# A change to a kernel

A Trainium2 kernel in Tile. Each change is traced through the code before it is run; then its result is given, and at the end why.

## The inputs

From the reference program:

~~~python
kernel_name = 'mk_sandwich_d1_jaxref_r4_343e3b'
_drawn_inputs = setup_inputs
def setup_inputs(seed: int=0):
    np.random.seed(seed)
    _w = jnp.asarray
    def _L0_attn_setup():
        import jax, jax.numpy as jnp
        import numpy as np
        H = 16
        G = 4
        THETA = 10000.0
        def _rope(x, cos, sin):
            x0 = x[..., ::2]
            x1 = x[..., 1::2]
            r0 = x0 * cos - x1 * sin
            r1 = x0 * sin + x1 * cos
            return jnp.stack([r0, r1], axis=-1).reshape(x.shape)
        key = jax.random.key(seed)
        ks = jax.random.split(key, 5)
        B, S, D = (2, 512, 256)
        return {'x': jax.random.normal(ks[0], (B, S, D), jnp.float32), 'Wq': jax.random.normal(ks[1], (D, D), jnp.float32) * 0.02, 'Wk': jax.random.normal(ks[2], (D, D // G), jnp.float32) * 0.02, 'Wv': jax.random.normal(ks[3], (D, D // G), jnp.float32) * 0.02, 'Wo': jax.random.normal(ks[4], (D, D), jnp.float32) * 0.02}
    _L0_attn_in = _L0_attn_setup()
    def _L0_ffn_setup():
        import jax, jax.numpy as jnp
        import numpy as np
        THRESH_FACTOR = 0.7
        def ternary_quantize(w):
            delta = THRESH_FACTOR * jnp.mean(jnp.abs(w))
            return jnp.where(w > delta, 1.0, jnp.where(w < -delta, -1.0, 0.0)).astype(w.dtype)
        key = jax.random.key(seed)
        k1, k2, k3 = jax.random.split(key, 3)
        B, S, D_IN, D_OUT = (8, 1024, 256, 256)
        inp = {'input': jax.random.normal(k1, (B, S, D_IN), dtype=jnp.float32), 'weight': jax.random.normal(k2, (D_OUT, D_IN), dtype=jnp.float32) * (1.0 / np.sqrt(D_IN)), 'alpha': jnp.ones((1,), dtype=jnp.float32), 'bias': jax.random.normal(k3, (D_OUT,), dtype=jnp.float32) * (1.0 / np.sqrt(D_IN))}
        return inp
    _L0_ffn_in = _L0_ffn_setup()
    _d = {'L0_attn_x': _L0_attn_in['x'], 'L0_attn_Wq': _L0_attn_in['Wq'], 'L0_attn_Wk': _L0_attn_in['Wk'], 'L0_attn_Wv': _L0_attn_in['Wv'], 'L0_attn_Wo': _L0_attn_in['Wo'], 'L0_ffn_weight': _L0_ffn_in['weight'], 'L0_ffn_alpha': _L0_ffn_in['alpha'], 'L0_ffn_bias': _L0_ffn_in['bias']}
    _x0 = _d['L0_attn_x']
    _d['L0_attn_x'] = jax.random.normal(jax.random.fold_in(jax.random.key(seed), 1), (8, 1024, 256), dtype=_x0.dtype)
    del _x0
    return _d
def setup_inputs(seed=0):
    import zlib
    import numpy as np
    out = dict(_drawn_inputs(seed))
    spreads = {}
    factors = {'L0_attn_Wq': 3.738, 'L0_attn_Wk': 3.697, 'L0_ffn_bias': 8.0}
    for name, (base, spread) in spreads.items():
        noise = np.random.default_rng([zlib.crc32(name.encode()), seed]).standard_normal(out[name].shape)
        drawn = base * np.exp(spread * noise) if base else spread * noise
        out[name] = jnp.asarray(drawn.astype(out[name].dtype))
    for name, factor in factors.items():
        out[name] = (out[name] * factor).astype(out[name].dtype)
    return out
~~~

## The kernel

This version passes the check below. Parts that the changes do not touch are left out, as marked.

~~~python
from contextlib import ExitStack
import concourse.bass as bass
import concourse.tile as tile
from concourse import mybir
from concourse.masks import make_identity
from concourse._compat import with_exitstack
F32 = mybir.dt.float32
F32R = mybir.dt.float32r
AF = mybir.ActivationFunctionType
ALU = mybir.AluOpType
AX = mybir.AxisListType
PSUM = bass.MemoryType.PSUM
DRAM = bass.MemoryType.DRAM
P = 128
H = 16
HKV = 4
G = H // HKV
HD = 16
UT = 4
UQ = UT * P
# ... lines 21 to 23 left out
def kernel_body(
    ctx: ExitStack,
# ... lines 26 to 41 left out
):
    nc = tc.nc
    B, S, D = x.shape
    DK = HKV * HD
    ROT = D + DK
    QKV = ROT + DK
    ND = D // P
    NK = S // P
    UPB = S // UQ
    NU = B * UPB
# ... lines 52 to 69 stand in the diff
        t = xp.tile([P, UT, D], F32, tag=tag, name=f"{tag}_{u}", bufs=bufs)
        src = x[b, half * UQ : (half + 1) * UQ, :].rearrange("(t p) d -> p t d", p=P)
        for ts in (slice(0, 2), slice(2, 4)) if u == 0 else (slice(0, 4),):
            nc.sync.dma_start(out=t[:, ts, :], in_=src[:, ts, :])
        return t
    x_sb = {0: load_x(0, "x", 2)}
# ... lines 76 to 83 left out
    nc.scalar.copy(ident_r, ident)
    wqkv = tailp.tile([P, ND, QKV], F32, tag="hl0", name="wqkv")
    for src, lo, n in ((w_q, 0, D), (w_k, D, DK), (w_v, ROT, DK)):
# ... lines 87 to 90 left out
    cos_k_sb = const.tile([P, NK, DK // 2], F32, name="cos_k_sb")
    sin_k_sb = const.tile([P, NK, DK], F32, name="sin_k_sb")
    nc.sync.dma_start(out=cos_k_sb, in_=cos_k)
    nc.sync.dma_start(out=sin_k_sb, in_=sin_k)
    fill_d = dram.tile([2, 32 * P], F32, tag="fill", name="fill_d", bufs=1)
    for half in range(UPB):
        tok = slice(half * UQ, (half + 1) * UQ)
        nc.sync.dma_start(out=cos_q_sb[:, tok], in_=cos_q[:, tok])
        nc.sync.dma_start(out=sin_q_sb[:, tok], in_=sin_q[:, tok])
        if half == 0:
            nc.sync.dma_start(out=fill_d.rearrange("i (p c) -> p i c", p=32), in_=fill)
            x_sb[1] = load_x(1, "x", 2)
    cos_kt_sb, sin_kt_sb = (const.tile([P, UPB, P], F32, name=f"{n}_kt_sb") for n in ("cos", "sin"))
    nc.sync.dma_start(out=cos_kt_sb, in_=cos_kt)
    nc.sync.dma_start(out=sin_kt_sb, in_=sin_kt)
    bias_bc = const.tile([P, D], F32, name="bias_bc")
# ... lines 107 to 109 left out
    k_st, v_aug, q_st = [], [], []
    for i in range(2):
        q_st.append(const.tile([P, G, 2, UQ], F32R, name=f"q_st{i}"))
    for i in range(3):
        k_st.append(const.tile([P, 2, S], F32R, name=f"k_st{i}"))
        v_aug.append(const.tile([P, NK, HKV, 32], F32, name=f"v_aug{i}"))
    def fill_rows(st, value, lo, n):
        flat = "p c t -> p (c t)" if len(st.shape) == 3 else "p j c t -> p (j c t)"
        for a in range(2):
            dst = st[64 * a + lo : 64 * a + lo + n].bitcast(F32).rearrange(flat)
            width = dst.shape[1]
            nc.sync.dma_start(
                out=dst, in_=fill_d[value : value + 1, 0:width].to_broadcast([n, width])
            )
    def fill_constant_parts(i):
        if i > 0:
            fill_rows(k_st[i], 1, NROW, 64 - NROW)
        nc.gpsimd.memset(v_aug[i], 1.0)
    def split_hi(eng, hi, src):
        if eng is nc.gpsimd:
            eng.tensor_scalar(hi, src, 1.0, 0.0, ALU.mult, ALU.add)
        else:
            nc.scalar.copy(hi, src)
    def split_lo(eng, lo, src, hi):
        eng.tensor_tensor(lo, src, hi.bitcast(F32), ALU.subtract)
    def split(eng, hi, lo, src, hi_eng=None):
        split_hi(hi_eng or eng, hi, src)
        split_lo(eng, lo, src, hi)
    def parts_of(w, name):
        return [const.tile(list(w.shape), F32R, name=name + l) for l in "hl"]
    def by_pairs(w):
# ... lines 141 to 153 stand in the diff
        ffn["ones"] = work.tile([P, P], F32, tag="qt", name="ones", bufs=1)
        nc.gpsimd.memset(ffn["ones"], 1.0)
        ffn["w"] = tailp.tile([P, ND, D], F32, tag="a0", name="fw")
        nc.sync.dma_start(out=ffn["w"], in_=ffn_w.rearrange("(c p) d -> p c d", p=P))
    def add_up():
        part = ffn["part"] = small.tile([P, 1], F32, tag="part", name="part")
        nc.vector.tensor_reduce(part, ffn["w"], AX.XY, ALU.add, apply_absolute_value=True)
    def threshold():
        tot = psum([P, 1], "tot")
        nc.tensor.matmul(tot, ffn["ones"], ffn["part"], start=True, stop=True)
        delta = ffn["delta"] = small.tile([P, 2], F32, tag="delta", name="delta")
        for i, sign in enumerate((1.0, -1.0)):
            nc.scalar.mul(delta[:, i : i + 1], tot, sign / (D * D))
    def ternarize():
        fw, delta = ffn["w"], ffn["delta"]
        nc.gpsimd.tensor_scalar(delta, delta, THRESH_FACTOR, 0.0, ALU.mult, ALU.add)
        up = ffn["up"] = tailp.tile([P, ND, D], F32, tag="a1", name="up")
        down = tailp.tile([P, ND, D], F32, tag="x10", name="down")
# ... lines 172 to 174 left out
    def transpose_ternary():
        pt = psum([P, ND, D], "pt_w")
        for oc in range(ND):
            for dc in range(ND):
                nc.tensor.transpose(
                    pt[:, dc, oc * P : (oc + 1) * P], ffn["up"][:, oc, dc * P : (dc + 1) * P], ident
                )
        nc.scalar.copy(wt, pt)
    def ln_stats(src):
        n = src.shape[1]
# ... lines 185 to 190 left out
        sc = small.tile([P, 2, 2], F32, tag="lnsc", name="lnsc")[:, :, :n]
        nc.gpsimd.tensor_scalar(sc[:, 1, :], mv[:, :, 1], EPS, 1.0, ALU.add, ALU.mult)
        nc.gpsimd.tensor_tensor(sc[:, 1, :], sc[:, 1, :], mhalf[:, :n], ALU.pow)
        nc.gpsimd.tensor_scalar(sc[:, 0, :], mv[:, :, 0], -1.0, 0.0, ALU.mult, ALU.add)
        return mv, sc
    def ln_apply(eng, dst, src, stats):
        mv, sc = stats
        for t in range(src.shape[1]):
            if eng is nc.scalar:
                eng.activation(dst[:, t, :], src[:, t, :], AF.Identity, bias=sc[:, 0, t : t + 1])
                eng.mul(dst[:, t, :], dst[:, t, :], sc[:, 1, t : t + 1])
                continue
            eng.tensor_scalar(
                dst[:, t, :],
                src[:, t, :],
                sc[:, 0, t : t + 1] if eng is nc.gpsimd else mv[:, t, 0:1],
                sc[:, 1, t : t + 1],
                ALU.add if eng is nc.gpsimd else ALU.subtract,
                ALU.mult,
            )
    def transposed(src, tag, name, copy=nc.scalar.copy):
        pt = psum([P, ND, 2 * P], f"pt_{name}", F32R)
# ... lines 213 to 217 left out
        dst = work.tile([P, ND, 2 * P], F32R, tag=tag, name=name, bufs=2 if tag[0] == "x" else 1)
        copy(dst, pt.bitcast(F32))
        return dst
    TERMS = ((0, 0), (0, 1), (1, 0))
    def chunk(part, c):
        return part[c] if isinstance(part, list) else part[:, c]
    def product(out, left, right, terms=TERMS):
        steps = [(i, j, c) for i, j in terms for c in range(ND)]
        for k, (i, j, c) in enumerate(steps):
            nc.tensor.matmul(
                out,
                chunk(left[i], c),
                chunk(right[j], c),
                start=(k == 0),
                stop=(k == len(steps) - 1),
            )
    def columns(parts, lo, n=P):
        return [part[:, :, lo : lo + n] for part in parts]
# ... lines 236 to 241 left out
    class Project:
        def __init__(self, u, eng):
# ... lines 244 to 252 left out
            else:
                self.xn = [
                    tailp.tile([P, 2, D], F32, tag=f"xn{p}", name=f"xn_{u}_{p}") for p in range(2)
                ]
                self.xs = [
                    [ep.tile([P, 2, D], F32R, tag="e", name=f"xs_{u}_{p}_{l}") for l in range(2)]
                    for p in range(2)
                ]
        def stats(self, p):
            self.sc[p] = ln_stats(x_sb[self.u][:, 2 * p : 2 * p + 2, :])
        def norm(self, p, eng=None):
            src = x_sb[self.u][:, 2 * p : 2 * p + 2, :]
            ln_apply(eng or self.eng, self.xn[p], src, self.sc[p])
# ... lines 266 to 274 left out
        def x(self, p, l):
            self.xt[p, l] = transposed(self.xs[p][l], f"xt{l}", f"xt{l}_{self.u}_{p}")
        def kv(self, p):
            if p == 0:
                self.pkv = psum([P, UQ], f"pkv_{self.u}")
            xt = [self.xt[p, l] for l in range(2)]
            product(self.pkv[:, self.tokens(p)], columns(wqkv_s, D, 2 * DK), xt)
            if p == 1:
                self.kv_t = qkp.tile([P, UQ], F32, tag="kv_t", name=f"kv_t_{self.u}")
                nc.scalar.copy(self.kv_t, self.pkv)
        def v(self):
            lo = 0 if self.u < 2 else DK
            pt = psum([P, UT, P], f"ptv_{self.u}")
            for t in range(UT):
                src = self.kv_t[lo:, t * P : (t + 1) * P]
                nc.tensor.transpose(pt[:, t, lo:], src, ident[lo:, lo:])
            if lo == 0:
                self.k_rot = qkp.tile([P, UT, DK], F32, tag="k_rot", name=f"k_rot_{self.u}")
                nc.scalar.copy(self.k_rot, pt[:, :, :DK])
            if self.u == 0:
                self.split_q(0, (0,))
            nc.scalar.copy(
                v_aug[self.b % 3][:, self.half * UT : (self.half + 1) * UT, :, 0:HD],
                pt[:, :, DK:].rearrange("p t (r d) -> p t r d", d=HD),
            )
        def rotate_k(self):
            eng, ts = self.eng, slice(self.half * UT, (self.half + 1) * UT)
            rot = self.k_rot
            t2 = work.tile([P, UT, DK], F32, tag="t2k", name=f"t2k_{self.u}", bufs=1)
# ... lines 304 to 308 left out
            cos = cos_k_sb[:, ts].unsqueeze(3).to_broadcast([P, UT, DK // 2, 2])
            eng.tensor_tensor(pairs, pairs, cos, ALU.mult)
            eng.tensor_tensor(rot, rot, t2, ALU.add)
        def split_k(self):
            self.k_parts = qkp.tile([P, UT, 2, DK], F32R, tag="k_parts", name=f"ks_{self.u}")
            hi, lo = (self.k_parts[:, :, l] for l in range(2))
            split(self.eng, hi, lo, self.k_rot, nc.scalar)
        def k(self):
            pt = psum([P, UQ], f"ptk_{self.u}", F32R)
            for t in range(UT):
                nc.tensor.transpose(
                    pt[:, t * P : (t + 1) * P],
                    self.k_parts[:, t].rearrange("p l d -> p (l d)"),
                    ident_r,
                )
            self.hl["k"] = ep.tile([P, UQ], F32R, tag="e", name=f"hlk_{self.u}")
# ... lines 325 to 332 stand in the diff
            src = d_k.rearrange("(m e) (g t) -> e g m t", e=2, t=P)
            for e in range(2):
                nc.sync.dma_start(out=self.k_rot[:, e, :], in_=src[e])
        def kt(self):
            rotate(
                self.eng, self.k_rot, cos_kt_sb[:, self.half], sin_kt_sb[:, self.half],
                work.tile([P, 2, P], F32, tag="t2k", name=f"t2k_{self.u}", bufs=1),
            )
            hl = qkp.tile([P, 2, 2, P], F32R, tag="k_parts", name=f"ks_{self.u}")
            split(self.eng, hl[:, 0], hl[:, 1], self.k_rot)
            dk = self.dk = dram.tile([2, DK, UQ], F32, tag="dk", name=f"dk_{self.u}")
            dst = dk.rearrange("l (m e) (g t) -> l e g m t", e=2, t=P)
            for l in range(2):
# ... lines 346 to 358 stand in the diff
            eng = eng or self.eng
            ts = slice(self.half * UQ + 2 * p * P, self.half * UQ + 2 * (p + 1) * P)
            rot = self.q_rot[:, :, self.tokens(p)]
            t2 = work.tile([P, 2, 2 * P], F32, tag="t2", name=f"t2_{self.u}_{p}", bufs=1)
            rotate(eng, rot, cos_q_sb[:, ts], sin_q_sb[:, ts], t2)
        def split_q(self, p, parts=(0, 1), eng=None, hi_eng=None):
            if "q" not in self.hl:
                self.hl["q"] = qkp.tile([P, 2, 2, UQ], F32R, tag="hl", name=f"hlq_{self.u}")
            eng, src = eng or self.eng, self.q_rot[:, :, self.tokens(p)]
            hi, lo = (self.hl["q"][:, l, :, self.tokens(p)] for l in range(2))
            if 0 in parts:
# ... lines 370 to 377 stand in the diff
            dq[self.u] = dram.tile([2, D, UQ], F32, tag="dq", name=f"dq_{self.u}")
            rows = dq[self.u].rearrange("l (b c i e) t -> l c b i (e t)", c=2, e=2, i=HD // 2)
            for l in range(2):
                for c in range(2):
                    src = self.hl["q"][64 * c : 64 * (c + 1), l].rearrange("p e t -> p (e t)")
                    nc.sync.dma_start(out=rows[l, c], in_=src.bitcast(F32))
        def stack_keys(self):
            keys = slice(self.half * UQ, (self.half + 1) * UQ)
            src = self.dk.rearrange("l (r a d) t -> a l d r t", a=2, d=HD)
            for a in range(2):
                for band, l in enumerate((0, 0, 1)):
                    row = 64 * a + HD * band
                    nc.sync.dma_start(
                        out=k_st[self.b % 3][row : row + HD, :, keys].bitcast(F32), in_=src[a, l]
                    )
    def row_pickers():
# ... lines 394 to 398 left out
        half = small.tile([P, P // 2], F32, tag="half", name="half", bufs=1)
        nc.vector.tensor_tensor(half, ident[:, : P // 2], ident[:, P // 2 :], ALU.add)
        eye = half.rearrange("p (a j d) -> p j a d", a=2, j=G)
        for e in range(2):
            for band, l in enumerate((0, 1, 0)):
                rows = sel[:, l, e].rearrange("p j (a b d e) -> p j a b d e", a=2, e=2, d=HD // 2)
                nc.vector.tensor_copy(rows[:, :, :, band, :, e], eye)
        eye = ident.rearrange("p (l r a d) -> p l r a d", l=2, r=2, a=2)
        for band, l in enumerate((0, 0, 1)):
            rows = selk.rearrange("p r (a b d) -> p r a b d", a=2, d=HD)
            nc.vector.tensor_copy(rows[:, :, :, band, :], eye[:, l])
        shift = const.tile([P, 1], F32, name="shift")
        rows = ident.rearrange("p (a d) -> p a d", a=2)[:, :, NROW:]
        nc.vector.tensor_reduce(shift, rows, AX.XY, ALU.add)
        nc.vector.tensor_scalar(shift, shift, -1.0, None, ALU.mult)
        low = const.tile([8 * UT, 1], F32, name="low")
        rows = ident[: 8 * UT, : 8 * UT].rearrange("p (a l x) -> p a l x", a=2, l=2)[:, :, 1]
        nc.vector.tensor_reduce(low, rows, AX.XY, ALU.add)
        nc.vector.tensor_scalar(low, low, -1.0, None, ALU.mult)
        return sel, selk, shift, low
    class PickRows:
        def __init__(self, sels):
            self.sel, self.selk, self.shift = sels[:3]
        def k(self, u, r):
            ps = psum([P, UQ], f"pk_{u}_{r}")
            nc.tensor.matmul(ps, self.selk[:, r], projects[u].hl["k"], start=True, stop=True)
            nc.scalar.activation(
                k_st[0][:, r, u * UQ : (u + 1) * UQ], ps, AF.Identity, bias=self.shift
            )
        def q(self, j, c, p=None):
            tok = slice(0, UQ) if p is None else slice(2 * p * P, 2 * (p + 1) * P)
            ps = psum([P, UQ], f"pqs_{j}_{c}")[:, tok]
            rows = slice(64 * c, 64 * (c + 1))
            for k, (l, e) in enumerate(((0, 0), (0, 1), (1, 0), (1, 1))):
                nc.tensor.matmul(
                    ps,
                    self.sel[rows, l, e, j, :],
                    projects[0].hl["q"][rows, l, e, tok],
                    start=(k == 0),
                    stop=(k == 3),
                )
            copy = nc.vector.tensor_copy if j == p == 0 else nc.scalar.copy
            copy(q_st[0][:, j, c, tok], ps)
# ... lines 442 to 449 left out
        fill_rows(q_st[u % 2], 0, NROW, 64 - NROW if u == 1 else 2)
    mx = {}
    def block_queries(i, r2=slice(None)):
        u, j = divmod(i, G)
        if u < NU - 1:
            return q_st[u % 2][:, j, r2, :]
# ... lines 456 to 495 stand in the diff
        nc.vector.tensor_reduce(m, halves, AX.X, ALU.max)
    def shift_rows(i):
        m = mhl.pop(i)
        pm = psum([8 * UT, P], f"pm_{i}")
        nc.tensor.transpose(pm, m.rearrange("p a l x -> p (a l x)"), ident)
        mh = work.tile([8 * UT, P], F32R, tag="mh", name=f"mh_{i}")
        nc.scalar.copy(mh, pm)
        mhl[i] = pm, mh
    def shift_low(i):
        pm, mh = mhl.pop(i)
        ml = work.tile([8 * UT, P], F32R, tag="ml", name=f"ml_{i}")
        nc.vector.scalar_tensor_tensor(ml, mh.bitcast(F32), sels[3], pm, ALU.mult, ALU.add)
        n = 4 * UT
        for a in range(2):
            row = 64 * a + NROW
            dst = block_queries(i)[row : row + 2].bitcast(F32)
            if len(dst.shape) == 4:
                dst = dst.rearrange("l j c t -> l (j c) t")
            shifts[i] = nc.sync.dma_start(out=dst, in_=ml[n * a : n * a + n, :].bitcast(F32)).ins
    es, av_ps, av_sb, d_av = {}, {}, {}, {}
    def exp_scores(n, r2, a, sc):
        i, kt = divmod(n, NK)
        queries = block_queries(i, r2)
        rows = slice(64 * a, 64 * a + 64)
        nc.tensor.matmul(
            sc if len(queries.shape) == 2 else sc.rearrange("p (j t) -> p j t", j=G),
            k_st[(i // G // UPB) % 3][rows, r2, kt * P : (kt + 1) * P],
            queries[rows],
# ... lines 524 to 538 stand in the diff
        va = v_aug[(i // G // UPB) % 3]
        if first == 0:
            av_ps[0] = ps_av.tile([P, UQ], F32, tag="av", name=f"av_{i}")
        for kt in range(first // UQ, (end - 1) // UQ + 1):
            lo, hi = max(first - kt * UQ, 0), min(end - kt * UQ, UQ)
            for r in (1, 2, 3, 0):
                nc.tensor.matmul(
                    av_ps[0][32 * r : 32 * r + 32, lo:hi],
                    va[:, kt, r, :],
                    es[i * NK + kt, r // 2, r % 2][:, lo:hi],
                    start=(kt == 0 and lo == 0),
                    stop=(kt == NK - 1 and hi == UQ),
                )
    def av_out(i):
        u, j = divmod(i, G)
        a = av_sb[u, j] = avp.tile([P, UQ], F32, tag="avsb", name=f"avsb_{i}")
        if i < NU * G - 1:
            nc.scalar.copy(a, av_ps[0])
        else:
            half = UQ // 2
            nc.scalar.copy(a[:, :half], av_ps[0][:, :half])
            nc.vector.tensor_copy(a[:, half:], av_ps[0][:, half:])
# ... lines 561 to 564 left out
    class Tail:
        width = 2
        def __init__(self, u):
            self.u = u
            self.xr = load_x(u, "xr", 1)
            self.a, self.on, self.hl, self.xt, self.x1, self.sc = {}, {}, {}, {}, {}, {}
        def new(self, what, p):
            shape, dtype = ([P, 2, 2, D], F32R) if what == "hl" else ([P, 2, D], F32)
            return tailp.tile(shape, dtype, tag=f"{what}{p}", name=f"{what}_{self.u}_{p}")
        def eng(self, p):
            return nc.gpsimd
        def copy(self, p):
            return nc.scalar.copy
        def tiles(self, p):
            return slice(self.width * p, self.width * (p + 1))
        def fetch(self):
# ... lines 581 to 587 left out
            self.den = small.tile([P, UQ // 8], F32, tag="den", name=f"den_{self.u}", bufs=1)
# ... lines 589 to 591 left out
        def invert(self):
# ... lines 593 to 603 left out
        def scale(self, c):
            nc.gpsimd.tensor_tensor(self.on[c], self.on[c], self.a[c], ALU.mult)
            self.split(c)
        def heads(self, t):
            tok = slice(t * P, (t + 1) * P)
            return [
                [self.hl[c][:, l].rearrange("p t d -> p (t d)")[:, tok] for c in range(2)]
                for l in range(2)
            ]
        def split(self, p):
            hl = self.hl[p] = self.new("hl", p)
            if self.eng(p) is nc.gpsimd:
                split_hi(nc.gpsimd, hl[:, 0], self.on[p])
            else:
                self.copy(p)(hl[:, 0], self.on[p])
# ... lines 619 to 630 stand in the diff
            self.eng(p).tensor_tensor(x1, x1, self.xr[:, self.tiles(p), :], ALU.add)
        def norm(self, p):
            self.on[p] = self.new("xn", p)
            ln_apply(self.eng(p), self.on[p], self.x1[p], self.sc[p])
        def stats_a(self, p):
            self.sc[p] = ln_stats(self.a[p])
            self.add(p)
        def stats_x(self, p):
            self.sc[p] = ln_stats(self.x1[p])
            self.norm(p)
            self.split(p)
        def stats_f(self, p):
            self.sc[p] = ln_stats(self.a[p])
            self.end(p)
        def ffn(self, p):
            eng = self.eng(p)
            pf = psum([P, self.width, D], f"pf_{self.u}_{p}")
            for t in range(self.width):
                xt = columns([self.xt[p, l] for l in range(2)], t * P)
                product(pf[:, t, :], xt, [wt], ((0, 0), (1, 0)))
            f = self.a[p] = self.new("a", p)
            bias = bias_bc.unsqueeze(1).to_broadcast([P, self.width, D])
            if eng is nc.gpsimd:
                nc.scalar.activation(f, pf, AF.Identity, scale=alpha_bc)
# ... lines 655 to 657 left out
        def end(self, p):
            u, f = self.u, self.a[p]
            ln_apply(self.eng(p), f, f, self.sc[p])
            self.eng(p).tensor_tensor(f, self.x1[p], f, ALU.add)
            b, half = divmod(u, UPB)
            tiles = out[b, half * UQ : (half + 1) * UQ, :].rearrange("(t p) d -> p t d", p=P)
            nc.sync.dma_start(out=tiles[:, self.tiles(p), :], in_=f)
    class LastTail(Tail):
        width = 1
        def __init__(self, u):
            super().__init__(u)
            self.xn = qkp.tile([P, UT, D], F32, tag="xn", name="xn_last", bufs=2)
        def new(self, what, p):
# ... lines 671 to 673 left out
            if what == "hl":
                tile = k_st[i][:, p // 2, (p % 2) * 2 * D : (p % 2 + 1) * 2 * D]
# ... lines 676 to 679 left out
        def copy(self, p):
            return nc.vector.tensor_copy if p == 1 else nc.scalar.copy
        def heads(self, t):
            return [self.xt[t, l] for l in range(2)]
        def n(self, t):
            pt = psum([P, G, HKV, 32], f"po_{self.u}_{t}")
# ... lines 686 to 691 left out
            if self.eng(t) is nc.gpsimd:
                po = work.tile([P, G, HKV, 32], F32, tag="qt", name=f"pos_{self.u}_{t}", bufs=1)
                nc.scalar.copy(po, pt)
                pt = po
            rec = small.tile([P, G, HKV], F32, tag="rec", name=f"rec_{self.u}_{t}")
# ... lines 697 to 705 left out
        def o(self, p):
            xt = transposed(self.hl[p][:, :, 0, :], "ot0", f"ot_{self.u}_{p}", self.copy(p))
            for l in range(2):
                self.xt[p, l] = xt[:, :, l * P : (l + 1) * P]
        x = o
        def sa(self, p):
            self.sc[p] = ln_stats(self.a[p])
        sf = sa
        def sx(self, p):
            self.sc[p] = ln_stats(self.x1[p])
        def warm(self, n):
            for _ in range(n):
                nc.tensor.matmul(self.junk, ident_r, k_st[1][:, 0, :UQ], start=True, stop=True)
    todo = {}
    def at(step, f, *args):
        assert step >= -START
        todo.setdefault(step, []).append((f, args))
# ... lines 723 to 727 left out
    def part(of, u, name, *args):
        getattr(of[u], name)(*args)
    wo_s = []
    def prepare_wo():
        wo = tailp.tile([P, ND, D], F32, tag="xn1", name="wo")
        rows = w_o.rearrange("(r c h d) n -> h r d c n", r=HKV, c=2, h=2)
        for i in range(2 * HKV):
            nc.sync.dma_start(out=wo[HD * i : HD * (i + 1)], in_=rows[i // HKV, i % HKV])
        wo_s.extend(parts_of(wo, "wo"))
        split(nc.gpsimd, *wo_s, wo)
    def load(u):
# ... lines 739 to 745 stand in the diff
        (10, "n", 0), (13, "o", 0), (15, "attn", 0), (16, "stats_a", 0), (19, "stats_x", 0),
        (21, "n", 1), (22, "x", 0), (23, "o", 1), (23, "ffn", 0), (24, "attn", 1),
        (25, "stats_a", 1), (25, "stats_f", 0), (26, "n", 2), (27, "stats_x", 1), (28, "o", 2),
# ... lines 749 to 761 stand in the diff
            nc.tensor.matmul(warm[0], ident_r, sels[0][:, 0, 0], start=True, stop=True)
    x_parts = [("x", p, l) for p in range(2) for l in range(2)]
    def pick(name, *args):
        getattr(picks[0], name)(*args)
    def second(name, *args):
        return lambda: getattr(projects[1], name)(*args)
    def third(name, *args):
        return lambda: getattr(projects[2], name)(*args)
    def behind_shift(i, f, *args):
        with tc.issue_after(shifts[i]):
            f(*args)
    for k, fs in enumerate((
        [second("x", 1, 0), second("x", 1, 1), second("kv", 0)],
        [second("kv", 1), (pick, "q", 0, 0, 1), (pick, "q", 0, 1, 1), second("v"),
         second("rotate_k"), second("split_k")],
        [(pick, "q", 1, 0), (keep_warm, 1)],
        [(keep_warm, 3), second("k"), (keep_warm, 4), (pick, "k", 1, 0), (pick, "k", 1, 1),
         (keep_warm, 2)],
        [(pick, "q", 1, 1), second("q_product", 0), third("stats", 0),
         third("norm", 0, nc.scalar)],
        [second("q_product", 1), third("stats", 1), third("hi", 0, nc.scalar), third("lo", 0),
         (pick, "q", 2, 0)],
        [(pick, "q", 2, 1), third("norm", 1, nc.scalar), third("hi", 1, nc.scalar),
         third("lo", 1), (keep_warm, 3), (fill_constant_parts, 1)],
# ... lines 786 to 792 stand in the diff
        [(fill_constant_parts, 2)],
        [],
        [third("q", 0)],
        [(behind_shift, 1, third("kt"))],
        [third("q", 1), (behind_shift, 1, stack_queries, 1)],
        [third("q_to_dram")],
# ... lines 799 to 801 left out
    def behind_latest(f, *args):
        behind_shift(max(shifts), f, *args)
    for u in range(3, NU):
        start = SPU * (u - 4)
        steps = P_FIRST if u == 3 else [k for k, *_ in P_PARTS]
# ... lines 807 to 813 left out
        first = 25 if u == 4 else steps[0]
        at(start + first, begin_project, u)
        for k, (_, *p) in zip([first + (u == 4), *steps[1:]], P_PARTS):
            behind = [behind_latest] if p[0] in ("kt", "q_to_dram") else []
            at(start + k, *behind, part, projects, u, *p)
    for u in range(2, NU):
        at(SPU * (u - 1) + 1, stack_queries, u)
    for u in range(NU - 1):
        start = SPU * (u + 1)
        at(start + 1, begin_tail, u)
        steps = [k for k, *_ in T_PARTS] if u < NU - 2 else T_LAST
        for k, (_, *p) in zip(steps, T_PARTS):
            at(start + k, part, tails, u, *p)
    at(SPU * (NU - 1) + 8, begin_tail, NU - 1)
    for k, *p in L_PARTS:
        at(SPU * (NU - 1) + k, part, tails, NU - 1, *p)
    def maxima_by(s):
# ... lines 831 to 883 stand in the diff
            if last == 4 * NK:
# ... lines 885 to 910 stand in the diff
    with tc.manual_schedule(engines={E.PE, E.DVE, E.Activation, E.Pool}):
        sels = row_pickers()
        warm.append(ps_av.tile([P, UQ], F32, tag="av", name="warm"))
        keep_warm(11)
        p0 = projects[0] = Project(0, nc.vector)
        p1 = projects[1] = Project(1, nc.gpsimd)
        for p in range(2):
            p0.stats(p)
        wqkv_s = parts_of(wqkv, "wqkv")
        nc.scalar.copy(by_place(wqkv_s[0]), by_pairs(wqkv))
        nc.scalar.copy(wqkv_s[0][:, :, D:], wqkv[:, :, D:])
# ... lines 922 to 926 left out
        split_lo(nc.gpsimd, wqkv_s[1][:, :, D:], wqkv[:, :, D:], wqkv_s[0][:, :, D:])
        split_lo(nc.gpsimd, by_place(wqkv_s[1]), by_pairs(wqkv), by_place(wqkv_s[0]))
# ... lines 929 to 933 left out
        for p in x_parts:
            part(projects, 0, *p)
        p0.q_product(0)
        p0.kv(0)
        p0.kv(1)
        p0.rotate_q(0)
# ... lines 940 to 942 left out
        p1.lo(0)
        p1.norm(1)
        p0.q_product(1)
        p0.rotate_k()
        p0.split_k()
        p0.split_q(0, (1,))
# ... lines 949 to 955 stand in the diff
        picks[0].k(0, 0)
        picks[0].q(0, 1, 0)
        picks[0].k(0, 1)
        p1.x(0, 0)
        p1.x(0, 1)
        p0.split_q(1, eng=nc.gpsimd, hi_eng=nc.scalar)
        for n in range(-START, 0):
            start_step(n)
        s = 0
        while s < 8:
            s = window(s)
    with tc.manual_schedule(engines={E.PE, E.DVE, E.Activation}):
        while s < 4 * NSTEP:
            s = window(s)
# ... lines 970 to 976 stand in the diff
        for name, p in (
            ("stats_x", 2), ("n", 3), ("warm", 5), ("o", 3), ("warm", 4), ("attn", 3), ("x", 2),
            ("warm", 4), ("sa", 3), ("ffn", 2), ("warm", 8), ("add", 3), ("sx", 3), ("sf", 2),
            ("norm", 3), ("split", 3), ("warm", 8), ("x", 3), ("end", 2), ("warm", 4), ("ffn", 3),
            ("stats_f", 3),
        ):
            getattr(last, name)(p)
def _tables(S, D, DK):
    import numpy as np
    inv = np.float32(1.0) / np.float32(10000.0) ** (
        np.arange(0, D, 2, dtype=np.float32) / np.float32(D)
    )
    ang = np.arange(S, dtype=np.float32)[:, None] * inv[None, :]
    c, s = np.cos(ang), np.sin(ang)
    ck, sk = (np.concatenate([t[:, : HD // 2]] * (DK // HD), axis=1) for t in (c, s))
    of_kt = [
        t.reshape(-1, UT, P, DK // 2).transpose(1, 3, 0, 2).reshape(P, -1, P) for t in (ck, sk)
# ... lines 994 to 1008 left out
def kernel(**inputs):
# ... lines 1010 to 1014 left out
    shape = given["L0_attn_x"].shape
    tables = _tables(shape[1], shape[2], given["L0_attn_Wk"].shape[1])
    for name, table in zip(_TABLES, tables):
        given[f"rope_{name}"] = table
    arrays, args = {}, []
    for name, a in given.items():
        arrays[f"in_{name}"] = a
        args.append(
            nc.dram_tensor(
                f"in_{name}", a.shape, mybir.dt.from_np(a.dtype), kind="ExternalInput"
            ).ap()
        )
    args.append(nc.dram_tensor("out_x", shape, F32, kind="ExternalOutput").ap())
    with tile.TileContext(nc, schedule_with_timeline_sim=True) as tc:
        kernel_body(tc, *args)
    r = run_bass_kernel_spmd(nc, [arrays], core_ids=[0])
    return r.results[0]["out_x"]
~~~

## The check

Each version is built for the chip and then run in the instruction-level simulator with its race detector on. The run must end, and the outputs must be finite and agree with the reference within bounds. A version can fail by a data race, a semaphore race, a deadlock, NaN or inf, wrong values, a read of memory that it has not written, or a refusal by the build. The simulator fills memory that was never written with NaN and refuses most reads of bytes that still belong to an earlier tile. Tile gives a tile its slot at its first write; tiles of one tag take their slots in the order in which the code first writes them, while other ready work may be reordered; a deadlock over slots is found when the kernel is built.

## Change 1, to the kernel above

~~~diff
--- before.py
+++ after.py
@@ -52,18 +52,20 @@
     NROW = 3 * HD
     SPU = G * NK
     NSTEP = NU * SPU
+    E_TILES = 13
     LEAD, START = 13, 10
     const = ctx.enter_context(tc.tile_pool(name="const", bufs=1))
     xp = ctx.enter_context(tc.tile_pool(name="xp", bufs=2))
     small = ctx.enter_context(tc.tile_pool(name="small", bufs=4))
     work = ctx.enter_context(tc.tile_pool(name="work", bufs=2))
     qkp = ctx.enter_context(tc.tile_pool(name="qkp", bufs=1))
-    ep = ctx.enter_context(tc.tile_pool(name="ep", bufs=13))
+    ep = ctx.enter_context(tc.tile_pool(name="ep", bufs=E_TILES))
     avp = ctx.enter_context(tc.tile_pool(name="avp", bufs=5))
     tailp = ctx.enter_context(tc.tile_pool(name="tailp", bufs=1))
     dram = ctx.enter_context(tc.tile_pool(name="dram", bufs=3, space=DRAM))
-    ps_mx = ctx.enter_context(tc.tile_pool(name="ps_mx", bufs=3, space=PSUM))
-    ps_e = ctx.enter_context(tc.tile_pool(name="ps_e", bufs=4, space=PSUM))
+    ps_mx = ctx.enter_context(tc.tile_pool(name="ps_mx", bufs=1, space=PSUM))
+    ps_e = ctx.enter_context(tc.tile_pool(name="ps_e", bufs=3, space=PSUM))
+    ps_m = ctx.enter_context(tc.tile_pool(name="ps_m", bufs=1, space=PSUM))
     ps_av = ctx.enter_context(tc.tile_pool(name="ps_av", bufs=1, space=PSUM))
     def load_x(u, tag, bufs):
         b, half = divmod(u, UPB)
@@ -141,13 +143,11 @@
         return w[:, :, :D].rearrange("p c (m e) -> p c e m", e=2)
     def by_place(w):
         return w[:, :, :D].rearrange("p c (e m) -> p c e m", e=2)
-    spare = [1]
+    spare = [[(ps_mx, "s1"), (ps_m, "mm"), *[(ps_e, "se")] * 3], 0]
     def psum(shape, name, dtype=F32):
-        if spare[0]:
-            spare[0] += 1
-            if spare[0] % 7 < 3:
-                return ps_mx.tile(shape, dtype, tag="sm", name=name)
-        return ps_e.tile(shape, dtype, tag="se", name=name)
+        pool, tag = spare[0][spare[1] % len(spare[0])]
+        spare[1] += 1
+        return pool.tile(shape, dtype, tag=tag, name=name)
     wt = const.tile([P, ND, D], F32R, name="wt")
     ffn = {}
     def measure():
@@ -325,8 +325,7 @@
             nc.scalar.copy(self.hl["k"], pt.bitcast(F32))
         def kv_and_dram(self):
             u = self.u
-            for p in range(2):
-                self.kv(p)
+            self.kv(1)
             d_k = dram.tile([DK, UQ], F32, tag="d_k", name=f"d_k_{u}")
             nc.sync.dma_start(out=d_k, in_=self.kv_t[:DK])
             self.k_rot = qkp.tile([P, 2, P], F32, tag="k_rot", name=f"k_rot_{u}")
@@ -346,13 +345,16 @@
                 for e in range(2):
                     nc.sync.dma_start(out=dst[l, e], in_=hl[:, l, e, :].bitcast(F32))
             self.stack_keys()
-        def q_product(self, p):
+        def q_half(self, p, e=0):
+            if e == 0:
+                self.pq = psum([P, 2, 2 * P], f"pq_{self.u}_{p}")
+            product(self.pq[:, e], columns(wqkv_s, e * P), [self.xt[p, l] for l in range(2)])
+        def q_product(self, p, halves=(0, 1)):
             if self.q_rot is None:
                 self.q_rot = qkp.tile([P, 2, UQ], F32, tag="xn", name=f"q_rot_{self.u}", bufs=2)
-            pq = psum([P, 2, 2 * P], f"pq_{self.u}_{p}")
-            for e in range(2):
-                product(pq[:, e], columns(wqkv_s, e * P), [self.xt[p, l] for l in range(2)])
-            nc.scalar.copy(self.q_rot[:, :, self.tokens(p)], pq)
+            for e in halves:
+                self.q_half(p, e)
+            nc.scalar.copy(self.q_rot[:, :, self.tokens(p)], self.pq)
         def tokens(self, p):
             return slice(2 * p * P, 2 * (p + 1) * P)
         def rotate_q(self, p, eng=None):
@@ -370,8 +372,8 @@
                 split_hi(hi_eng or eng, hi, src)
             if 1 in parts:
                 split_lo(eng, lo, src, hi)
-        def q(self, p):
-            self.q_product(p)
+        def q(self, p, halves=(0, 1)):
+            self.q_product(p, halves)
             self.rotate_q(p)
             self.split_q(p)
         def q_to_dram(self):
@@ -456,40 +458,50 @@
         return q_st[u % 2][:, :, r2, j * P : (j + 1) * P]
     def head_and_tile(i, r2, t):
         return r2 * UT + t if i // G < NU - 1 else 2 * t + r2
-    unmeasured, taken, mhl, shifts = [[], []], [0], {}, {}
-    def max_half(a):
-        if taken[0] % (4 * NK) == 0:
+    groups, singles, taken, mhl, shifts = [], [[], []], [0], {}, {}
+    def group_of_maxima():
+        if not groups:
             i = taken[0] // (4 * NK)
             mx[i] = small.tile([P, 2, 2 * UT, 2], F32, tag="mx", name=f"mx_{i}")
             late = range(2) if i == 0 else (None,)
-            order = [
-                (i, t, r2, ch if first is None else first)
-                for first in late for t in range(UT) for r2 in range(2)
-                for ch in (range(2) if first is None else (first,))
-            ]
-            for queue in unmeasured:
-                queue.extend(order)
-        return a if unmeasured[a] else 1 - a
-    def max_scores(a, pool=ps_mx, tag="sm"):
-        i, t, r2, ch = unmeasured[a].pop(0)
+            for half in late:
+                keys = range(2) if half is None else (half,)
+                order = [(i, t, r2, ch) for t in range(UT) for r2 in range(2) for ch in keys]
+                while len(order) >= 3:
+                    groups.extend(((order[0], order[1]), (order[0], order[2])))
+                    del order[:3]
+                groups.extend((None, x) for x in order)
+        return groups[0]
+    def max_scores(item, a, sm):
+        i, t, r2, ch = item
         u = i // G
         queries = block_queries(i, r2)
         queries = queries[:, t * P : (t + 1) * P] if u < NU - 1 else queries[:, t]
         rows = slice(64 * a, 64 * a + 64)
-        sm = pool.tile([P, 512], F32, tag=tag, name=f"sm_{i}_{a}_{t}_{r2}_{ch}")
-        nc.tensor.matmul(
-            sm,
-            queries[rows],
-            k_st[(u // UPB) % 3][rows, r2, ch * 512 : (ch + 1) * 512],
-            start=True,
-            stop=True,
-        )
+        keys = k_st[(u // UPB) % 3][rows, r2, ch * 512 : (ch + 1) * 512]
+        nc.tensor.matmul(sm, queries[rows], keys, start=True, stop=True)
+        taken[0] += 1
+    def max_one(a):
+        item = group_of_maxima()[0]
+        if not (singles[0] or singles[1]):
+            for queue in singles:
+                queue.append(item)
+        a = a if singles[a] else 1 - a
+        i, t, r2, ch = item = singles[a].pop()
+        sm = ps_mx.tile([P, 512], F32, tag="s1", name=f"s1_{a}_{i}_{t}_{r2}_{ch}")
+        max_scores(item, a, sm)
         x = head_and_tile(i, r2, t)
         nc.vector.tensor_reduce(mx[i][:, a, x, ch : ch + 1], sm, AX.X, ALU.max)
-        taken[0] += 1
+    def max_two(a):
+        i, t, r2, ch = item = groups.pop(0)[1]
+        sm = ps_mx.tile([P, 2, 512], F32, tag="s2", name=f"s2_{i}_{t}_{r2}_{ch}")
+        for k in range(2):
+            max_scores(item, (a + k) % 2, sm[:, k])
+        x = head_and_tile(i, r2, t)
+        nc.vector.tensor_reduce(mx[i][:, :: -1 if a else 1, x, ch], sm, AX.X, ALU.max)
         if taken[0] % (4 * NK) == 0:
             shift_join(i)
-            due.append((taken[0] + (4 if i < 3 else 6), i))
+            due.append((taken[0] + (3 if i < 3 else 6), i))
     def shift_join(i):
         m = mhl[i] = small.tile([P, 2, 2, 2 * UT], F32, tag="mc", name=f"mc_{i}")
         halves = mx.pop(i).unsqueeze(2).to_broadcast([P, 2, 2, 2 * UT, 2])
@@ -524,15 +536,18 @@
             start=True,
             stop=True,
         )
-    def exp_half(s):
-        return s % 2
     def exp_one(s, late=False):
         n, (r2, a) = s // 4, divmod(s % 4, 2)
         assert n // NK in shifts
         i, kt = divmod(n, NK)
         e = es[n, r2, a] = ep.tile([P, UQ], F32, tag="e", name=f"e_{i}_{kt}_{r2}_{a}")
-        pool, tag = (ps_mx, "sm") if late and a else (ps_e, "se")
-        sc = pool.tile([P, 512], F32, tag=tag, name=f"se_{i}_{kt}_{r2}_{a}")
+        name = f"se_{i}_{kt}_{r2}_{a}"
+        if not (late and a):
+            sc = ps_e.tile([P, 512], F32, tag="se", name=name)
+        elif r2:
+            sc = ps_mx.tile([P, 2, 512], F32, tag="s2", name=name)[:, 0]
+        else:
+            sc = ps_mx.tile([P, 512], F32, tag="s1", name=name)
         exp_scores(n, r2, a, sc)
         nc.scalar.activation(e, sc, AF.Exp, scale=1.0 / D**0.5)
     def av_piece(i, first, end):
@@ -619,12 +634,15 @@
             split_lo(self.eng(p), hl[:, 1], self.on[p], hl[:, 0])
         def x(self, p, l):
             self.xt[p, l] = transposed(self.hl[p][:, l], f"ot{l}", f"ot{l}_{self.u}_{p}")
-        def attn(self, p):
-            pa = psum([P, self.width, D], f"pa_{self.u}_{p}")
-            for t in range(self.width):
-                product(pa[:, t, :], self.heads(self.width * p + t), wo_s)
+        def attn_half(self, p, t=0):
+            if t == 0:
+                self.pa = psum([P, self.width, D], f"pa_{self.u}_{p}")
+            product(self.pa[:, t, :], self.heads(self.width * p + t), wo_s)
+        def attn(self, p, tiles=None):
+            for t in tiles or range(self.width):
+                self.attn_half(p, t)
             self.a[p] = self.new("a", p)
-            self.copy(p)(self.a[p], pa)
+            self.copy(p)(self.a[p], self.pa)
         def add(self, p):
             x1 = self.x1[p] = self.new("x1", p)
             ln_apply(self.eng(p), x1, self.a[p], self.sc[p])
@@ -739,7 +757,7 @@
         x_sb[u] = load_x(u, "x", 2)
     P_PARTS = (
         (30, "begin", 0), (35, "x", 0, 0), (36, "x", 0, 1), (37, "begin", 1), (43, "x", 1, 0),
-        (45, "x", 1, 1), (49, "kv_and_dram"), (51, "q", 0), (54, "kt"), (53, "v"), (55, "q", 1),
+        (45, "x", 1, 1), (48, "kv", 0), (49, "kv_and_dram"), (50, "q_half", 0), (51, "q", 0, (1,)), (54, "kt"), (53, "v"), (55, "q_half", 1), (55, "q", 1, (1,)),
         (62, "q_to_dram"),
     )
     L_PARTS = (
@@ -749,13 +767,13 @@
         (29, "attn", 2), (29, "x", 1), (30, "stats_a", 2), (30, "ffn", 1), (31, "stats_f", 1),
     )
     T_PARTS = (
-        (2, "fetch"), (7, "invert"), (8, "scale", 0), (9, "scale", 1), (12, "attn", 0),
-        (15, "attn", 1), (15, "stats_a", 0), (17, "stats_a", 1), (19, "stats_x", 0),
+        (3, "fetch"), (7, "invert"), (8, "scale", 0), (9, "scale", 1), (12, "attn_half", 0), (12, "attn", 0, (1,)),
+        (15, "attn_half", 1), (15, "attn", 1, (1,)), (15, "stats_a", 0), (17, "stats_a", 1), (19, "stats_x", 0),
         (23, "stats_x", 1), (24, "x", 0, 0), (25, "x", 0, 1), (26, "ffn", 0), (27, "x", 1, 0),
         (29, "x", 1, 1), (31, "ffn", 1), (31, "stats_f", 0), (33, "stats_f", 1),
     )
-    P_FIRST = (47, 51, 52, 54, 57, 58, 59, 60, 62, 61, 63, 64)
-    T_LAST = (2, 3, 4, 5, 9, 10, 11, 14, 17, 20, 21, 21, 22, 24, 25, 26, 23, 27)
+    P_FIRST = (47, 51, 52, 54, 57, 58, 59, 59, 60, 60, 62, 61, 63, 63, 64)
+    T_LAST = (3, 5, 6, 7, 9, 9, 10, 10, 11, 14, 17, 20, 21, 21, 22, 24, 25, 26, 23, 27)
     warm = []
     def keep_warm(n):
         for _ in range(n):
@@ -786,7 +804,7 @@
         [third("x", 0, 0), (pick, "q", 3, 0), (keep_warm, 3)],
         [third("x", 0, 1), (pick, "q", 3, 1), second("rotate_q", 0), (keep_warm, 2)],
         [third("x", 1, 0), third("x", 1, 1), second("split_q", 0)],
-        [third("kv_and_dram"), second("rotate_q", 1)],
+        [third("kv", 0), third("kv_and_dram"), second("rotate_q", 1)],
         [third("v"), second("split_q", 1), second("q_to_dram")],
         [],
         [],
@@ -831,53 +849,57 @@
         return s + 4 * START + 2 * sum(s >= k for k in (28, 36, 52, 68, 84, 100))
     def banked(f, args):
         return f in (shift_rows, threshold, transpose_ternary) or (
-            f is part and args[2] in ("x", "q", "v", "kv_and_dram", "attn", "ffn", "n", "o")
+            f is part and args[2] in ("x", "kv", "kv_and_dram", "q_half", "q", "v", "attn_half", "attn", "ffn", "n", "o")
         )
     REGULAR = 40
     LAG = 6
+    GAP, COLUMNS = 100, 21
+    WEIGHT = {"x": 46, "v": 33, "ffn": 112, "n": 50, "o": 46}
+    WEIGHT |= {k: 81 for k in ("kv", "kv_and_dram", "q_half", "q", "attn_half", "attn")}
     ready = []
     def at_hand():
         return bool(due) and (due[0][0] <= taken[0] or taken[0] == 4 * NSTEP)
-    def waits_for_bank():
-        return any(banked(*p) for p in ready) or at_hand()
     def window_size(s):
-        left = 4 * NK - s % (4 * NK)
         if taken[0] == 4 * NSTEP:
             return 4 - s % 4
-        size = 3 if s >= REGULAR and waits_for_bank() else 4
-        return left if left < 4 else 3 if left in (5, 6) else size
-    def maxima_of(s, size):
-        return max(0, min(maxima_by(s + size), 4 * NSTEP) - taken[0])
+        return min(3, 4 * NK - s % (4 * NK))
+    def more_maxima(s):
+        if taken[0] == 4 * NSTEP:
+            return False
+        return taken[0] + (3 if group_of_maxima()[0] else 2) <= maxima_by(s) + 1
     def collect(n):
         ready.extend(todo.pop(n, ()))
     def do_parts(banks):
         if at_hand():
             ready.insert(0, (shift_rows, (due.pop(0)[1],)))
+        weight = 0
         while ready:
             f, args = ready[0]
             if banked(f, args):
                 if banks == 0:
                     break
                 banks -= 1
+                weight += WEIGHT.get(args[2], 30) if f is part else 25
             ready.pop(0)
             f(*args)
             if f is shift_rows:
                 split_later.append(args[0])
+        return weight
     def take_low():
         while split_later:
             shift_low(split_later.pop(0))
     def start_step(n):
-        for q in range(4):
-            max_scores(max_half((q + 1) % 2), *((ps_e, "se") if q == 3 else ()))
-            if q == 1:
-                take_low()
+        while more_maxima(4 * n + 4):
+            if group_of_maxima()[0]:
+                max_one(1)
+            max_two(0)
+            take_low()
         collect(n)
         do_parts(99)
     done, split_later, av_at = [], [], [0]
     def av_until(end):
         i, first = divmod(av_at[0], 4 * NK)
-        last = end - i * 4 * NK
-        last = 4 * NK if last >= 4 * NK - 2 else last
+        last = min(end - i * 4 * NK, 4 * NK)
         if last > first:
             av_piece(i, first * P, last * P)
             av_at[0] += last - first
@@ -885,26 +907,39 @@
                 done.append(i)
     def window(s):
         late, size = taken[0] == 4 * NSTEP, window_size(s)
+        regular = REGULAR <= s and not late
+        spare[0] = [(ps_m, "mm")] if regular else [(ps_m, "mm"), (ps_e, "se")]
         if done:
             av_out(done.pop())
-        n, half, end = maxima_of(s, size), None, s + size
-        first = s
-        while s < end or n > 0:
-            for _ in range(min(2, end - s)):
-                exp_one(s, late)
-                half = exp_half(s)
-                s += 1
-            if s - first <= 2:
-                take_low()
-            for _ in range(n if s == end else min(2, n)):
-                half = max_half(1 - half)
-                max_scores(half)
-                n -= 1
+        first, end = s, s + size
+        half = [s % 2]
+        def exps(n):
+            for k in range(s, min(s + n, end)):
+                exp_one(k, late)
+                half[0] = k % 2
+            return min(s + n, end)
+        if more_maxima(end):
+            if group_of_maxima()[0]:
+                max_one(1 - half[0])
+                s = exps(size - 1)
+            else:
+                s = exps(1)
+            take_low()
+            max_two(1 - half[0])
+        s = exps(size)
         take_low()
+        while more_maxima(end):
+            if group_of_maxima()[0]:
+                max_one(1 - half[0])
+            max_two(half[0])
         for step in range(first // 4, s // 4):
             collect(step)
-        do_parts(4 - size if REGULAR <= first and not late else 99)
-        av_until(s - (4 if late else LAG))
+        weight = do_parts(1 if regular else 99)
+        if late:
+            av_until(s - 4)
+        else:
+            least = (s + 3 - E_TILES + 3) // 4 * 4
+            av_until(min(s - LAG, max(least, av_at[0] + round((GAP - weight) / COLUMNS))))
         return s
     E = mybir.EngineType
     due, picks = [], []
@@ -949,7 +984,7 @@
         p1.hi(1, nc.scalar)
         p0.rotate_q(1, nc.gpsimd)
         p0.k()
-        spare[0] = 0
+        spare[0] = [(ps_m, "mm"), *[(ps_e, "se")] * 3]
         picks.append(PickRows(sels))
         picks[0].q(0, 0, 0)
         p1.lo(1, nc.vector)
@@ -970,7 +1005,7 @@
         av_until(s)
         av_out(done.pop())
         assert av_at[0] == s and not (todo or due or ready or split_later or done)
-    spare[0] = 1
+    spare[0] = [(ps_mx, "s1"), (ps_m, "mm"), *[(ps_e, "se")] * 3]
     with tc.manual_schedule(engines={E.PE, E.DVE, E.Activation, E.Pool}):
         last = tails[NU - 1]
         last.junk = ps_av.tile([P, UQ], F32, tag="av", name="junk")
~~~

### Trace

1. Hunks in order.
- Pools: `E_TILES = 13` names the old count. PSUM becomes `ps_mx` bufs=1 (tags `s1` and `s2`), `ps_e` bufs=3, `ps_m` bufs=1 (tag `mm`), `ps_av` bufs=1.
- `psum()`: rotates over the list `spare[0]`.
- `kv_and_dram` now does only `kv(1)`; `kv(0)` is a separate part.
- `q_half`/`q_product`: `self.pq` is opened in one part and may be finished in another.
- Maxima: groups of three or two; `max_one` uses `s1`, `max_two` uses the two-bank `s2` and one reduce.
- `exp_one`: late scores of half a=1 go to `s2`/`s1`.
- `attn_half`/`attn`: `self.pa` is split in the same way.
- Part tables: P_PARTS, T_PARTS, P_FIRST, T_LAST and the `third("kv", 0)` entry.
- Windows: size 3, one banked part per regular window, AV amount by weight. `spare[0]` is set per phase.

2. PSUM space. `s1` takes 1 bank, `s2` is [P,2,512] F32 = 4096 B = 2 banks, `se` takes 3, `mm` 1 and `av` 1. The total is 8 banks of 2 KiB, which is what the Trainium skill's PSUM page gives per partition. It fits exactly.

3. Does each matmul stay inside a bank? `sm[:, k]` is 512 F32 = 2 KiB, one bank each. The late `[:, 0]` slice is also one bank. The `max_two` reduce reads two banks from one PSUM input, which is a single tensor input. The output `mx[i][:, :: -1 if a else 1, x, ch]` has two elements, and with a=1 slot k=0 holds half 1, so the reversed write puts it in row 1. The indices agree.

4. Do the groups cover each maximum once? For i ≥ 1, `order` has 4·2·2 = 16 items. Five rounds of three give 10 groups that carry a single, then one `(None, x)`: 10·3 + 2 = 32 = 4*NK. For i = 0 each half has 8 items: 4 groups of 3 and 2 of 2, which is 16. `singles` holds item 0 for both halves and is drained by the two groups that name it. `taken` therefore lands on 32m, then 32m+3, 32m+6, ..., 32m+30, 32m+32. Coverage is right.

5. Is `pq`, `pa` or `pkv` open across another `mm` tile? In a regular window `spare[0] = [(ps_m, "mm")]`, so every `psum()` takes the single `mm` slot. A tile opened by `q_half` is released only after `nc.scalar.copy(self.q_rot..., self.pq)`, in the later part `("q", 0, (1,))`. Whatever calls `psum()` in between would need the same slot. This depends on the exact windows.

6. Window ends. `min(3, 4 * NK - s % (4 * NK))` gives ends at 3, 6, ..., 30, 32 within each block of 32. Step k is collected at the first end ≥ 4(k+1). Each regular window runs one banked part.

7. When does `shift_rows` come? For s ≥ 100 `maxima_by(s)` = s + 40 + 12 = s + 52, so a group is taken if the new count is ≤ end + 53. For i ≥ 3 the due value is 32(i+1) + 6. That count needs end ≥ 32(i+1) - 47, so the first end is 18 within its block. `do_parts` inserts `shift_rows` at the front of `ready`, ahead of anything waiting, and it uses the one bank. Nothing in `at_hand()` asks whether `pq` is open.

8. Run for u = 3, the first project with the split. P_FIRST less 32 puts kv and kv_and_dram at step 27, q_half and q at 28, v at 29, and q_half and q at 31. At end 114 taken reaches 166 ≤ 167, so shift_rows(4) runs first. Then kv at 117, kv_and_dram at 120, q_half at 123, q at 126, v at 128, q_half at 131, q at 134. The next shift is at 146. No pair is cut.

9. Run for u = 4 (start = 0) with tail 0 (start = 32).
- x of step 35 is ready at 146, where the shift takes the bank; it runs at 149, and x of step 36 at 152.
- x of step 43 is collected at 178, again behind a shift, and runs at 181.
- attn_half 0 runs at 184, attn 0 at 187, x of step 45 at 190.
- Step 47 is collected at 192: attn_half 1 at 192, attn 1 at 195.
- Step 48 needs end ≥ 196: kv(0) at 198. Step 49 needs ≥ 200: kv_and_dram at 201, which closes pkv.
- Step 50 needs ≥ 204: `q_half(0)` at 204. It opens `pq_4_0` in `mm` and writes half e=0.
- End 207: `range(204//4, 207//4)` is `range(51, 51)`, so nothing is collected. taken = 259, since 262 > 260. The window has no banked part.
- End 210: step 51 is collected, putting `("q", 0, (1,))` in `ready`. Before that, the window's group took taken from 259 to 262 (262 ≤ 263). The due entry for i = 7 was set at 256 + 6 = 262, so `at_hand()` is true. `shift_rows(7)` goes first, banks drops to 0, and `q` breaks out until window 213.

10. Consequence at end 210. `pm = psum([8 * UT, P], ...)` is the next `mm` tile, first written by `nc.tensor.transpose(pm, ...)`. The slot belongs to `pq_4_0`, whose last reader is the ACT copy. That copy needs the e=1 product on PE, which is written after the transpose. PE and Activation are both in `manual_schedule(engines={E.PE, E.DVE, E.Activation})`, taken as keeping code order, so PE cannot pass the transpose. The transpose waits for the copy, the copy for the later matmuls, and those for the transpose: a cycle.

11. Could backlog shift q_half after the shift? Non-banked parts such as `stats_a` and `begin` do not use the count, and at 198 the banked queue is empty, so q_half does run at 204. Could `pm` use another pool? Here s = 207 ≥ 40 and taken = 259 < 4*NSTEP at entry, so `regular` is true and the list has one entry. Both escapes are closed.

12. Remaining places. `q_half(1)` and `q(1)` of step 55 are collected together at 224 and run adjacently, with no shift near (the next is at 242). The AV limit: `least` keeps at most 13 unconsumed `e` tiles live, (s+3-13+3)//4*4 ≥ s-10, which leaves room for the next three. `late` uses `s1`, `s2` and `se`, each read by the exp right after. In start steps the list is mm plus three `se`, and no `psum()` call stands there between `second("kv", 0)` and `second("kv", 1)`.

13. Weighing. Arithmetic, banks and coverage hold. The single `mm` slot held by `pq_4_0` across `shift_rows(7)` is fixed by the written order, so it appears on every schedule and when the kernel is built. The forecast is a slot deadlock found by the build. The remaining doubt lies in left-out lines that might move a part.

Verdict before the run: it deadlocks (chance of passing: 8 in 100).

### Result

The version deadlocked.

~~~text
DeadlockException: Deadlock detected!
Tile x_7_6196 (needed by I-6197, InstDMACopy from kernel.py::75) is waiting for a slot of tag 'x' of pool 'xp' (bufs=2); all of that tag's slots are held by x_5_3300, x_6_4748.
Tile xr_2_5158 (needed by I-5159, InstDMACopy from kernel.py::75) is waiting for a slot of tag 'xr' of pool 'xp' (bufs=1); all of that tag's slots are held by xr_1_3710.
Tile pm_7_3037 (needed by I-3038, InstMatmult from kernel.py::512) is waiting for a slot of tag 'mm' of pool 'ps_m' (bufs=1); all of that tag's slots are held by pq_4_0_2979.
If the tiles on a line above must be live at the same time, raise bufs= for their tag or give some of them another tag.
  line 1063, in kernel: with tile.TileContext(nc, schedule_with_timeline_sim=True) as tc:
~~~

## Trying a fix

Steps 9 and 10 found it: `pm_7` waits for the one `mm` slot that `pq_4_0` holds, because `do_parts` puts `shift_rows(7)` between `q_half` and `q`; the `x_7` and `xr_2` lines are likely knock-on. The repair here is to keep shifts out of every opened pair, the `kv` and `attn_half` ones too.

~~~diff
--- before.py
+++ after.py
@@ -857,6 +857,8 @@
     WEIGHT = {"x": 46, "v": 33, "ffn": 112, "n": 50, "o": 46}
     WEIGHT |= {k: 81 for k in ("kv", "kv_and_dram", "q_half", "q", "attn_half", "attn")}
-    ready = []
+    ready, opened = [], [False]
     def at_hand():
+        if opened[0]:
+            return False
         return bool(due) and (due[0][0] <= taken[0] or taken[0] == 4 * NSTEP)
     def window_size(s):
@@ -881,4 +883,5 @@
                 banks -= 1
                 weight += WEIGHT.get(args[2], 30) if f is part else 25
+                opened[0] = f is part and args[2] in ("kv", "q_half", "attn_half")
             ready.pop(0)
             f(*args)
~~~

At end 210 `q` now runs first and closes `pq_4_0`; `shift_rows(7)` follows at 213 and its low part at the window from 213, before block 7 starts at 224. The same guard covers `attn_half(1)` of the last regular tail, open at 1967 when a shift falls due at 1970. The parts queue is first in, first out, so printed pairs stay adjacent among banked parts. A left-out line or a later slot conflict remains the main risk, and it is moderate. Chance of passing: 80 in 100.

The patched version read memory that it had not written, or went out of bounds.

~~~text
RuntimeError: Attempt to read data for sbuf tensor q_st0_134 (id: 21) accessed memory that's uninitialized
~~~

### A second try, on top of the first

The run shows the slot fault gone and another one, which it hid, now showing. The message says that `q_st0` is read before it is written. Before the start steps only the queries of `picks[0].q(0, 0, 0)` and `q(0, 1, 0)` are there: tiles 0 and 1. The old `start_step` took four maxima a step, so two steps used just those tiles. Now the limit is 4n + 45: step -10 stops at 3, step -9 goes on to 9. The third group pairs `order[3]`, tile 1, with `order[4]`, tile 2. The picks of tiles 2 and 3 stand in the second list, likely step -9, whose parts follow its maxima. The group lines of change 1 set it off. Those picks must come one step earlier; their `split_q(1)` already stands before the start steps. In front of `kv` 0 they cut no pair.

~~~diff
--- before.py
+++ after.py
@@ -790,6 +790,7 @@
             f(*args)
     for k, fs in enumerate((
-        [second("x", 1, 0), second("x", 1, 1), second("kv", 0)],
-        [second("kv", 1), (pick, "q", 0, 0, 1), (pick, "q", 0, 1, 1), second("v"),
+        [(pick, "q", 0, 0, 1), (pick, "q", 0, 1, 1), second("x", 1, 0), second("x", 1, 1),
+         second("kv", 0)],
+        [second("kv", 1), second("v"),
          second("rotate_k"), second("split_k")],
         [(pick, "q", 1, 0), (keep_warm, 1)],
~~~

The queries of tiles 2 and 3 are written in step -10, before the group that reads tile 2. The second key half starts at count 19 in step -6, after its picks in step -7; block 1 starts at 35 in step -2, after its picks. Both moved tiles close before `kv` 0 opens its own, so no slot cycle arises. The mapping of lists to steps is left out, and later faults may still be hidden. Chance of passing: 82 in 100.

The patched version passed the check.

The two runs confirm both faults and both cures: with the guard the deadlock went, and with the moved picks the patched version passed, though it was not run on a chip. The last patch cures its fault and gives up the old place of two picks: PE now reaches them before `second("x", 1, 0)`. "Those picks must come one step earlier" is too strong: a `start_step` limit of `4 * n + 3` holds the third group back too. The second cause guessed at the left-out mapping of lists to steps.

## Why change 1 failed

The rule that decides the deadlock comes from the message (one slot, still held) and from the code's manual order: the last read of a tile of a one-slot tag must not depend on work that stands, on an engine in manual order, behind an instruction that waits for the next tile of that tag. The earlier kernel kept both products and the copy inside one `q_product` call, so no shift could fall between them.

The second fault has another rule: a read placed in the code before the first write of its bytes has nothing to wait for, so it finds memory never written. It comes from the check's refusal of a read of memory that the kernel has not written and from the code order of `start_step`, where the maxima precede the parts. The old fixed count of four maxima a step protected it.

On a chip. The build stops while the instructions are being ordered, so no program exists and nothing reaches a chip.

The trace in hindsight. The forecast rests on the real cause of the deadlock. Steps 9 and 10 decided it; 204, 207, 210, 259 and 262 all recount, and the message names both tiles.

Step 7 is false for i = 3: "the first end is 18 within its block". Its due value 134 exceeds the limit 131 at end 82, so the first end is 85, which is 21 within the block.

Step 4, "taken therefore lands on 32m, then 32m+3", fails for m = 0, where 12 is followed by 14, 16, 19. Neither touches the finding.

Step 10's reading of manual order, "taken as keeping code order", was an assumption; the deadlock supports it. The doubt about left-out lines moving a part is settled for this pair.

The trace named no second fault. Step 4 counted that each maximum is taken once, but no step set the start steps' counts against the picks that write their queries. Step 12 also passed over the `attn_half(1)` of tail 14, which the guard of the patched version covers as well.

To carry over. When a change splits the filling of a single-slot tile over two scheduled parts, list every call that can be inserted between them, including one put at the front of the queue, and run the window counts to see whether it takes the same tag before the tile's last read. When it also regroups the readers of a buffer that is filled step by step, recount for each early step which bytes are read and whether their writes already stand before it.
